# A change to a kernel

A Trainium2 kernel in raw Bass. Each change is traced through the code before it is run; then its result is given, and at the end why.

## The inputs

From the reference program:

~~~python
kernel_name = 'mk_pixart_resid_d1_seqx_r8_116e7c'
~~~

The reference program's inputs, by name, type and shape:

~~~text
x: float32 [8, 128, 256]
ctx_2048: float32 [8, 128, 256]
itok_B_779_1933: int32 [8]
L0_ffn_Wg: float32 [256, 8]
L0_ffn_W1: float32 [8, 256, 352]
L0_ffn_W3: float32 [8, 256, 352]
L0_ffn_W2: float32 [8, 352, 256]
L0_ffn_sw1: float32 [256, 352]
L0_ffn_sw3: float32 [256, 352]
L0_ffn_sw2: float32 [352, 256]
~~~

## The kernel

This version passes the check below. Parts that the changes do not touch are left out, as marked.

~~~python
from contextlib import ExitStack
import concourse.bass as bass
import numpy as np
from concourse import mybir
F32 = mybir.dt.float32
F32R = mybir.dt.float32r
BF16 = mybir.dt.bfloat16
I32 = mybir.dt.int32
U32 = mybir.dt.uint32
ALU = mybir.AluOpType
ACT = mybir.ActivationFunctionType
AX_X = mybir.AxisListType.X
P = 128
B, D = 8, 256
H, HD = 8, 16
NH = B * H
NG = NH // 4
E, C, F = 8, 128, 352
DC = D // P
FC = 3
FL = F - 2 * P
# ... lines 22 to 24 left out
ROWS = 32
NS = 3
NPT = 3
LAG = 7
# ... lines 29 to 31 left out
TURNS = NH // 2
CHUNKS = ((0, 1), (1, 2), (2, 4), (4, 6), (6, B))
EAGER = 2
LATE = {2: 3, 3: 7, 4: 14}
IDENT, TRI, ECOL, NUMBER = 0, P, 2 * P, 2 * P + B * E
OWN, SHIFT = NUMBER + B, NUMBER + B + 2
CONST_COLS = SHIFT + 2
WG = E
S1, S3, S2 = 0, DC * (F + WG), DC * (F + WG) + DC * F
SCOLS = S2 + FC * D
W1, W3, W2 = 0, DC * F, 2 * DC * F
WCOLS = W2 + FC * D
UP_HALVES = ((W1, W3), (W3, W2))
NW = 5
DW = D + 2
NO_TOKEN = 4 * B * P
LOADS = ((0, 1), (1, 2), (2, 4), (4, E))
# ... lines 49 to 55 stand in the diff
TTURN, THI, TLOW = turns(LAG + 10, 10), turns(LAG + 10, 11), turns(LAG + 10, 12)
TAIL = END + 3
# ... lines 58 to 60 left out
MROW = [4 * b + 4 for b in range(B)]
X_USERS = sorted((t, kind, b) for kind, of in (("maxima", MROW), ("output", OUT_TURN), ("back", OUT_BACK),
# ... lines 63 to 69 stand in the diff
    c = np.zeros((P, CONST_COLS), np.float32)
    r = np.arange(P)
    c[r, IDENT + r] = 1.0
# ... lines 73 to 75 left out
    for half in range(2):
# ... lines 77 to 79 left out
def block_kernel(nc, x, ctx_in, lens, wg, w1, w3, w2, sw1, sw3, sw2, consts, out):
    with ExitStack() as es:
        def sb(name, shape, dt):
            return es.enter_context(nc.sbuf_tensor(name, shape, dt))
        def sem(name):
            return es.enter_context(nc.semaphore(name))
        xd_dram = nc.dram_tensor("expert_rows", [E * C, DW], F32, kind="Internal").ap()
        out_rows = out.rearrange("b p d -> (b p) d")
        cst = sb("cst", [P, CONST_COLS], F32)
# ... lines 89 to 99 stand in the diff
        rstd = sb("rstd", [P, B], F32)
# ... lines 101 to 110 left out
        att = sb("att", [P, 2, 2, P], F32)
# ... lines 112 to 116 left out
        x2 = rk
        xhi = sb("xhi", [P, B, DC, P], F32R)
        xlo = sb("xlo", [P, B, DC, P], F32R)
# ... lines 120 to 146 stand in the diff
        ldif = sb("ldif", [P, B, E], F32)
# ... lines 148 to 151 left out
        gate = sb("gate", [P, B], F32)
# ... lines 153 to 155 left out
        cum = sb("cum", [P, B, E], F32)
        pos = sb("pos", [P, B], F32)
        past = sb("past", [P, B], F32)
# ... lines 159 to 168 stand in the diff
        ehi = [ew[:, 0, 0, :], ew[:, 1, 0, :], xhi_flat[:, 0:W2], shi[:, 0:W2]]
        elo = [ew[:, 0, 1, :], ew[:, 1, 1, :], xlo_flat[:, 0:W2], slo[:, 0:W2]]
# ... lines 171 to 178 stand in the diff
        ld_shared = sem("ld_shared")
        ld_w = [sem(f"ld_w{e}") for e in range(E)]
        ld_w2 = [sem(f"ld_w2_{e}") for e in range(E)]
        ld_m = [sem(f"ld_m{i}") for i in range(2)]
        xd_zeroed, xd_sent = sem("xd_zeroed"), sem("xd_sent")
        ld_xe = [sem(f"ld_xe{i}") for i in range(len(LOADS))]
        base_stored, out_sent = sem("base_stored"), sem("out_sent")
        gathered = [sem(f"gathered{e}") for e in range(E)]
        empty_set, numbered = sem("empty_set"), sem("numbered")
        eps_set, ones_set, pad_set, hpad_set = (sem(s) for s in ("eps_set", "ones_set", "pad_set", "hpad_set"))
        cst_copied, len_f, len_ln, len_own = sem("cst_copied"), sem("len_f"), sem("len_ln"), sem("len_own")
        k_eager, k_made, q_eager, q_made = (sem(s) for s in ("k_eager", "k_made", "q_eager", "q_made"))
        q_stats, q_mv, q_ln, q_rstd, q_rs, q_shift = (
            sem(s) for s in ("q_stats", "q_mv", "q_ln", "q_rstd", "q_rs", "q_shift"))
        v_turned, v_copied = sem("v_turned"), sem("v_copied")
        scored, maxed = sem("scored"), sem("maxed")
        nm_turned, nm_row = sem("nm_turned"), sem("nm_row")
        shifted, exped, valued = sem("shifted"), sem("exped"), sem("valued")
        o_copied, o_turned, inverted, scaled, o_back, added = (
            sem(s) for s in ("o_copied", "o_turned", "inverted", "scaled", "o_back", "added"))
        x_stats, x_mv, x_ln, x_rstd, x_shift, x2_made = (
# ... lines 200 to 209 stand in the diff
                             "e_down", "e_out"))
        block = es.enter_context(nc.Block())
# ... lines 212 to 215 left out
        def _(sp):
# ... lines 217 to 219 left out
            def load_maxima(b):
                sp.wait_ge(nm_row, b + 1)
                for half in range(2):
                    sp.dma_start(qz[HD * (1 - half):P:ROWS, b, half, :],
                                 mrow[4 * half:4 * half + 4, b % 2, :]).then_inc(ld_m[b % 2], 16)
            def load_expert(e):
                if e == 0:
# ... lines 227 to 233 stand in the diff
                                 w[e].rearrange("(c p) f -> p c f", p=P)).then_inc(ld_w[e], 16)
                for c in range(FC):
                    rows = P if c < 2 else FL
                    sp.dma_start(down_at[e][c][0:rows], w2[e, c * P:c * P + rows]).then_inc(ld_w2[e], 16)
# ... lines 238 to 254 left out
            for b in range(B):
# ... lines 256 to 258 left out
                if b + 1 == NW:
                    sp.wait_ge(empty_set, 2)
                    sp.dma_start(xd_dram.rearrange("(n p) d -> p n d", p=P),
                                 zero[:].unsqueeze(1).broadcast_to([P, E, DW])).then_inc(xd_zeroed, 16)
# ... lines 263 to 275 stand in the diff
            nc.gpsimd.memset(onesb[:], 1.0).then_inc(ones_set, 1)
            nc.gpsimd.memset(vext[:, :, :, :, HD:], 1.0).then_inc(ones_set, 1)
            def queries(b, half):
# ... lines 279 to 298 left out
            def token_norm(b):
                pool.wait_ge(x_rstd, b + 1)
                nc.gpsimd.tensor_scalar(mrs2[:, b:b + 1], mv2[:, b, 0:1], rstd2[:, b:b + 1], -1.0, ALU.mult,
                                        ALU.mult).then_inc(x_shift, 1)
                pool.wait_ge(x_shift, b + 1)
                nc.gpsimd.tensor_scalar(x2[:, b, 0:D], xs[:, b, :], rstd2[:, b:b + 1], mrs2[:, b:b + 1],
                                        ALU.mult, ALU.add).then_inc(x2_made, 1)
# ... lines 306 to 326 left out
            def send_rows(part):
                a, z = ROUTED[part]
                pool.wait_ge(xd_zeroed, 16)
                pool.wait_ge(x2_made, z)
                pool.wait_ge(numbered, 1)
                pool.wait_ge(route, routed(part, "gate"))
                for b in range(a, z):
                    nc.gpsimd.indirect_dma_start(
                        xd_dram, bass.IndirectOffsetOnAxis(ap=idx_s[:, b:b + 1], axis=0), x2[:, b, :], None,
                        bounds_check=E * C - 1, oob_is_err=False).then_inc(xd_sent, 16)
            def expert_low(e, k):
                a, z = UP_HALVES[k]
# ... lines 339 to 349 stand in the diff
                return bass.IndirectOffsetOnAxis(ap=xe[:, e, D:D + 1].bitcast(U32), axis=0)
            pool.wait_ge(base_stored, 16 * B)
# ... lines 352 to 366 left out
        def _(dve):
# ... lines 368 to 399 left out
            def maximum(n):
# ... lines 401 to 406 left out
                scores_bank = bank[n % (2 * NS) if n < FIRST else n % NS]
                nc.vector.tensor_reduce(nm[:, b % 2, :, place], scores_bank[:].rearrange("p (u c) -> p u c", u=2),
# ... lines 409 to 428 stand in the diff
                dve.wait_ge(x_stats, b + 1)
                nc.vector.bn_aggr(mv2[:, b, :], st2[:, b, :]).then_inc(x_mv, 1)
            def token_norm(b):
                dve.wait_ge(x_rstd, b + 1)
                nc.vector.tensor_scalar(x2[:, b, 0:D], xs[:, b, :], mv2[:, b, 0:1], rstd2[:, b:b + 1],
# ... lines 434 to 449 stand in the diff
                    cand[:, a:z, :].rearrange("p b e -> p (b e)"), ldif[:, a:z, :].rearrange("p b e -> p (b e)"), 0.0,
                    cst[:, ECOL + E * a:ECOL + E * z], ALU.is_ge, ALU.mult).then_inc(route, 1)
                dve.wait_ge(route, routed(part, "cand"))
                nc.vector.tensor_reduce(first[:, a:z], cand[:, a:z, :], AX_X, ALU.max).then_inc(route, 1)
                dve.wait_ge(route, routed(part, "first"))
                nc.vector.tensor_tensor(oh[:, a:z, :], cand[:, a:z, :], first[:, a:z].unsqueeze(2).broadcast_to(wide),
                                        ALU.is_equal).then_inc(route, 1)
            def find_rows(part):
                a, z = ROUTED[part]
                dve.wait_ge(pos_done, part + 1)
                nc.vector.tensor_tensor(cum[:, a:z, :], counts[:, E * a:E * z].rearrange("p (b e) -> p b e", e=E),
                                        oh[:, a:z, :], ALU.mult).then_inc(route, 1)
                dve.wait_ge(route, routed(part, "cum"))
                nc.vector.tensor_reduce(pos[:, a:z], cum[:, a:z, :], AX_X, ALU.add).then_inc(route, 1)
                dve.wait_ge(route, routed(part, "pos"))
                nc.vector.tensor_scalar(past[:, a:z], pos[:, a:z], float(C), float(2 * E * C), ALU.is_gt,
                                        ALU.mult).then_inc(route, 1)
                nc.vector.scalar_tensor_tensor(slot[:, a:z], first[:, a:z], -float(C), pos[:, a:z], ALU.mult,
                                               ALU.add).then_inc(route, 1)
                dve.wait_ge(route, routed(part, "slot"))
                nc.vector.scalar_tensor_tensor(idx_s[:, a:z], slot[:, a:z], float(E * C - 1), past[:, a:z], ALU.add,
                                               ALU.add).then_inc(route, 1)
            def weigh_tokens(part):
                a, z = ROUTED[part]
                dve.wait_ge(route_tanh, 2 * part + 2)
                nc.vector.reciprocal(lrec[:, a:z, :], lden[:, a:z, :]).then_inc(route, 1)
                dve.wait_ge(route, routed(part, "rec"))
                nc.vector.tensor_reduce(lsum[:, a:z], lrec[:, a:z, :], AX_X, ALU.add).then_inc(route, 1)
                dve.wait_ge(route, routed(part, "lsum"))
# ... lines 479 to 487 stand in the diff
                    maximum(2 * t)
# ... lines 489 to 494 left out
                if t == LAG + 2:
                    nc.vector.tensor_copy(trib[:], cst[:, TRI:TRI + P]).then_inc(cst_copied, 1)
                    nc.vector.tensor_copy(x2[:, :, D:D + 1].bitcast(U32),
                                          cst[:, NUMBER:OWN].unsqueeze(2)).then_inc(numbered, 1)
                for i, begin in LATE.items():
                    if t == begin:
                        query_stats(i)
# ... lines 502 to 521 stand in the diff
                dve.wait_ge(ew_hi, 2 * e + k + 1)
                nc.vector.tensor_tensor(elo[e % 4][:, a:z], wup[e][:, a:z], ehi[e % 4][:, a:z].bitcast(F32),
                                        ALU.subtract).then_inc(ew_lo, 1)
            def rows_low(e):
# ... lines 526 to 529 left out
                nc.vector.tensor_tensor(rlo[:, e % 2], rows_bank[:, 0:D], rhi[:, e % 2].bitcast(F32),
                                        ALU.subtract).then_inc(xe_lo, 1)
            def expert_hidden(e):
# ... lines 533 to 539 stand in the diff
                dve.wait_ge(e_down, e + 1)
# ... lines 541 to 572 stand in the diff
            rows_low(1)
# ... lines 574 to 587 left out
        def _(act):
# ... lines 589 to 624 left out
            def copy_output(b):
# ... lines 626 to 628 left out
                nc.scalar.copy(osum[:, b % 2, :], O[:]).then_inc(o_copied, 1)
            def token_rstd(b):
                act.wait_ge(x_mv, b + 1)
                nc.scalar.activation(lnv2[:, b:b + 1], mv2[:, b, 1:2], ACT.Ln, bias=epst[:, 0:1]).then_inc(x_ln, 1)
                act.wait_ge(x_ln, b + 1)
# ... lines 634 to 654 stand in the diff
            eager_keys(1)
            for t in range(TAIL):
# ... lines 657 to 663 left out
                for when, work in ((OUT_COPY, copy_output), (TRSTD, token_rstd)):
                    if t in when:
                        work(when.index(t))
                if 0 <= t - LAG < TURNS:
                    exponentials(2 * (t - LAG))
# ... lines 669 to 693 stand in the diff
                    act.wait_ge(e_up, e - 1)
                rows_bank = ht_bank[e] if e < 2 else y_bank[e % 2]
                nc.scalar.copy(rhi[:, e % 2], rows_bank[:, 0:D]).then_inc(xe_hi, 1)
            def expert_hT(e):
# ... lines 698 to 700 left out
                nc.scalar.copy(hTe[:, e % 2, :], ht_bank[e % 2][:, 0:FC * P]).then_inc(eh_copied, 1)
            def expert_silu(e):
# ... lines 703 to 740 stand in the diff
                expert_silu(e)
                if 1 <= e < E - 2:
                    expert_high(e + 2, 0)
# ... lines 744 to 751 left out
        def _(pe):
            ident = cst[:, IDENT:IDENT + P]
# ... lines 754 to 760 stand in the diff
                for _ in range(n):
                    nc.tensor.matmul(X[:].rearrange("p (n c) -> p n c", c=P), onesb[:],
                                     onesb[:].unsqueeze(1).broadcast_to([P, 4, P]), start=True, stop=True)
# ... lines 764 to 810 left out
            def shifted_scores(n, c):
# ... lines 812 to 818 left out
                mm = nc.tensor.matmul(sc_bank[n % NS][:, c * D:(c + 1) * D], kz[rows, b, half, c * P:(c + 1) * P],
# ... lines 820 to 822 left out
            def weigh_values(m, c):
                b, first = divmod(m, 2)
                pe.wait_ge(exped, 4 * m + 4)
                if m == 0:
                    pe.wait_ge(v_copied, B // 2)
                if first == 0 and b >= 1:
                    pe.wait_ge(o_copied, b)
                for i in range(4):
                    h = HEADS[4 * first + i]
                    g, j = divmod(h, 4)
                    mm = nc.tensor.matmul(O[32 * j:32 * j + 32, g * D:(g + 1) * D], vext[:, b, c, h, :],
                                          pt[:, m % NPT, i, c * D:(c + 1) * D],
                                          start=(c == 0), stop=(c == 1), skip_group_check=True)
                if c == 1:
                    mm.then_inc(valued, 1)
# ... lines 838 to 884 stand in the diff
                if part == 0:
                    pe.wait_ge(ones_set, 2)
                    pe.wait_ge(cst_copied, 1)
                    pe.wait_ge(x_lo, B)
# ... lines 889 to 892 left out
                for b in range(z - 1):
                    n = max(a, b + 1)
                    mm = nc.tensor.matmul(counts[:, E * n:E * z].rearrange("p (b e) -> p b e", e=E),
                                          onesb[:], oh[:, b:b + 1, :].broadcast_to([P, z - n, E]),
                                          start=False, stop=(b == z - 2), skip_group_check=True)
                mm.then_inc(pos_done, 1)
# ... lines 899 to 905 stand in the diff
                if t < LAG and t % 2 == 0:
                    first_half, heads = range(2), range(2 * t, min(2 * t + 4, 2 * LAG))
# ... lines 908 to 927 left out
                for when, work in ((MROW[1:], turn_maxima), (OUT_TURN, turn_output), (OUT_BACK, turn_back),
                                     (TTURN, turn_tokens)):
                    if t in when:
# ... lines 931 to 970 stand in the diff
                for c in range(DC):
# ... lines 972 to 980 stand in the diff
                else:
# ... lines 982 to 986 left out
                for c in range(DC):
# ... lines 988 to 1001 stand in the diff
                    mm = nc.tensor.transpose(ht_bank[e % 2][:, c * P:(c + 1) * P], he[:, e % 2, c * P:(c + 1) * P],
                                             ident)
                mm.then_inc(eh_turned, 1)
            def expert_down(e):
# ... lines 1006 to 1011 left out
                for c in range(FC):
                    rows = P if c < 2 else FL
                    mm = nc.tensor.matmul(y_bank[(e + 1) % 2][:, 0:D], hTe[0:rows, e % 2, c * P:(c + 1) * P],
                                          down_at[e][c][0:rows],
                                          start=(c == 0), stop=(c == FC - 1))
                mm.then_inc(e_down, 1)
            shared_up(1, 0)
            turn_output(B - 1)
# ... lines 1020 to 1047 stand in the diff
                expert_up(e)
                if e >= 2:
# ... lines 1050 to 1057 left out
def kernel(x, ctx_2048, itok_B_779_1933, L0_ffn_Wg, L0_ffn_W1, L0_ffn_W3, L0_ffn_W2, L0_ffn_sw1, L0_ffn_sw3,
# ... lines 1059 to 1067 left out
    for name, a in given.items():
        a = np.ascontiguousarray(a)
        arrays[f"in_{name}"] = a
        args.append(nc.dram_tensor(f"in_{name}", a.shape, mybir.dt.from_np(a.dtype), kind="ExternalInput").ap())
# ... lines 1072 to 1075 left out
~~~

## The check

Each version is built for the chip and then run in the instruction-level simulator with its race detector on. The run must end, and the outputs must be finite and agree with the reference within bounds. A version can fail by a data race, a semaphore race, a deadlock, NaN or inf, wrong values, a read of memory that it has not written, or a refusal by the build. The simulator fills memory that was never written with NaN and refuses most reads of bytes that still belong to an earlier tile.

## Change 1, to the kernel above

~~~diff
--- before.py
+++ after.py
@@ -49,7 +49,7 @@
 END = TURNS + LAG
 def turns(offset, *last):
     return [4 * b + offset for b in range(B - len(last))] + [END + n for n in last]
-WEIGH = [(2 * m + LAG + 3, 2 * m + LAG + 4) for m in range(NG)]
+WEIGH = [(2 * m + LAG + 3, 2 * m + LAG + 4) for m in range(NG - 1)] + [(END, END)]
 OUT_COPY, OUT_TURN, OUT_SCALE = turns(LAG + 6, 3), turns(LAG + 7, 4), turns(LAG + 7, 5)
 OUT_BACK, OUT_ADD, STATS = turns(LAG + 8, 6), turns(LAG + 8, 7), turns(LAG + 8, 7)
 TRSTD, TNORM = turns(LAG + 9, 8), turns(LAG + 9, 9)
@@ -63,7 +63,10 @@
                                                ("tokens", TTURN)) for b, t in enumerate(of))
 ROUTE = ("lmax", "ldif", "cand", "first", "oh", "cum", "pos", "past", "slot", "idx", "rec", "lsum", "ltwo",
          "gate")
-ROUTED = ((0, 3), (3, 6), (6, B))
+ROUTED = ((0, 4), (4, B))
+HALF = B // 2
+UPS = ((0, 2), (0, 0), (0, 1), (1, 2), (1, 0), (1, 1))
+ROWS_OF = (P, P, FL)
 def routed(part, step):
     return part * len(ROUTE) + ROUTE.index(step) + 1
 def constants():
@@ -89,11 +92,7 @@
         trib = sb("trib", [P, P], BF16)
         onesb = sb("onesb", [P, P], BF16)
         xs = sb("xs", [P, B, D], F32)
-        cs = sb("cs", [P, B, D], F32)
         rk = sb("rk", [P, B, DW], F32)
-        qz = sb("qz", [P, B, 2, D], F32)
-        kz = sb("kz", [P, B, 2, D], F32)
-        vext = sb("vext", [P, B, 2, H, 2 * HD], F32)
         st = sb("st", [P, B, 6], F32)
         mv = sb("mv", [P, B, 2], F32)
         lnv = sb("lnv", [P, B], F32)
@@ -120,27 +119,9 @@
         shi = sb("shi", [P, SCOLS], F32R)
         slo = sb("slo", [P, SCOLS], F32R)
         wraw = sb("wraw", [P, NW, SCOLS], F32)
-        qz_flat, kz_flat, vext_flat = (t[:].rearrange(names) for t, names in (
-            (qz, "p b h c -> p (b h c)"), (kz, "p b h c -> p (b h c)"), (vext, "p b c h e -> p (b c h e)")))
         sraw = wraw[:, 0, :]
-        hs = qz_flat[:, 0:B * FC * P].rearrange("p (b f) -> p b f", b=B)
-        he = kz_flat[:, 0:2 * FC * P].rearrange("p (n f) -> p n f", n=2)
-        hTe = kz_flat[:, 2 * FC * P:4 * FC * P].rearrange("p (n f) -> p n f", n=2)
-        cs_flat = cs[:].rearrange("p b d -> p (b d)")
-        kz_free, qz_free, vext_free, cs_free = 4 * FC * P, B * FC * P, E * D, 0
-        wup = [wraw[:, e, 0:W2] for e in range(NW)] + [
-            kz_flat[:, kz_free:kz_free + W2], vext_flat[:, vext_free:vext_free + W2], cs_flat[:, cs_free:cs_free + W2]]
-        down_at = [[wraw[:, e, W2 + c * D:W2 + (c + 1) * D] for c in range(FC)] for e in range(NW)]
-        down_at.append([kz_flat[:, kz_free + W2 + c * D:kz_free + W2 + (c + 1) * D] for c in range(FC)])
-        down_at.append([qz_flat[:, qz_free + c * D:qz_free + (c + 1) * D] for c in range(FC)])
-        down_at.append([cs_flat[:, cs_free + W2:cs_free + W2 + D]] + [
-            vext_flat[:, vext_free + W2 + c * D:vext_free + W2 + (c + 1) * D] for c in range(2)])
-        sig = [cs_flat[:, cs_free + W2 + D:cs_free + W2 + D + F],
-               kz_flat[:, kz_free + W2 + FC * D:kz_free + W2 + FC * D + F]]
         xe = rk
-        hThi = sb("hThi", [P, 2, FC * P], F32R)
-        hTlo = sb("hTlo", [P, 2, FC * P], F32R)
-        res = vext_flat[:, 0:E * D].rearrange("p (e d) -> p e d", e=E)
+        res = xs
         zero = sb("zero", [P, DW], F32)
         lg = sb("lg", [P, B, E], F32)
         lmax = sb("lmax", [P, B], F32)
@@ -159,10 +140,24 @@
         slot = sb("slot", [P, B], F32)
         idx_s = sb("idx_s", [P, B], U32)
         with ExitStack() as attention:
-            pt = attention.enter_context(nc.sbuf_tensor("pt", [P, NPT, 4, 2 * D], F32))
-            osum = attention.enter_context(nc.sbuf_tensor("osum", [P, 2, 2 * D], F32))
+            def attend(name, shape):
+                return attention.enter_context(nc.sbuf_tensor(name, shape, F32))
+            cs = attend("cs", [P, B, D])
+            qz, kz = attend("qz", [P, B, 2, D]), attend("kz", [P, B, 2, D])
+            vext = attend("vext", [P, B, 2, H, 2 * HD])
+            pt = attend("pt", [P, NPT, 4, 2 * D])
+            osum = attend("osum", [P, 2, 2 * D])
+        late = sb("late", [P, 4, 4 * P], F32)
+        sig, lgt = [late[:, i] for i in range(3)], late[:, 3]
+        hThi = sb("hThi", [P, 2, FC, 4 * P], F32R)
+        hTlo = sb("hTlo", [P, 2, FC, 4 * P], F32R)
+        wlate = sb("wlate", [P, E - NW, WCOLS], F32)
         ew = sb("ew", [P, 2, 2, W2], F32R)
-        sb("pad", [P, NPT * 8 * D - 4 * W2], F32)
+        he = sb("he", [P, 2, FC * P], F32)
+        hTe = sb("hTe", [P, 2, FC * P], F32)
+        whole = [wraw[:, e, 0:WCOLS] for e in range(NW)] + [wlate[:, e] for e in range(E - NW)]
+        wup = [w[:, 0:W2] for w in whole]
+        down_at = [[w[:, W2 + c * D:W2 + (c + 1) * D] for c in range(FC)] for w in whole]
         rhi = sb("rhi", [P, 2, D], F32R)
         rlo = sb("rlo", [P, 2, D], F32R)
         xhi_flat, xlo_flat = (t[:].rearrange("p b c t -> p (b c t)") for t in (xhi, xlo))
@@ -171,8 +166,12 @@
         bank = [es.enter_context(nc.psum_tensor(f"bank{i}", [P, 512], F32)) for i in range(8)]
         mx_bank, sc_bank, O, X = bank[0:NS], bank[NS:2 * NS], bank[6], bank[7]
         turned_out, back = X[:].rearrange("p (u h e) -> p u h e", u=2, h=H), X[:, 0:D]
-        u1_bank, u3_bank = (bank[0], bank[3], bank[5]), (bank[1], bank[4], bank[6])
-        ht_bank, y_bank, counts = (bank[2], bank[5]), bank[6:8], bank[7]
+        u1_bank, u3_bank = (bank[0], bank[3], bank[2]), (bank[1], bank[4], bank[5])
+        eu1_bank, eu3_bank = (bank[3], bank[0]), (bank[4], bank[1])
+        ht_bank, y_bank, base_bank = (bank[2], bank[5]), bank[6:8], bank[0:2]
+        counts, logits = bank[6], bank[7][:, 0:B * E].rearrange("p (b e) -> p b e", e=E)
+        last_bank = bank[6]
+        last_out, last_back = last_bank[:].rearrange("p (u h e) -> p u h e", u=2, h=H), last_bank[:, 0:D]
         ld_cst, ld_len = sem("ld_cst"), sem("ld_len")
         ld_ctx = [sem(f"ld_ctx{i}") for i in range(len(CHUNKS))]
         ld_x = [sem(f"ld_x{i}") for i in range(len(CHUNKS))]
@@ -200,10 +199,12 @@
             sem(s) for s in ("x_stats", "x_mv", "x_ln", "x_rstd", "x_shift", "x2_made"))
         x_turned, x_hi, x_lo = sem("x_turned"), sem("x_hi"), sem("x_lo")
         s_hi, s_lo = sem("s_hi"), sem("s_lo")
-        up_done, silu_done, lg_copied, h_made = (sem(s) for s in ("up_done", "silu_done", "lg_copied", "h_made"))
+        up_done, silu_done, lg_copied, lg_turned, h_made = (
+            sem(s) for s in ("up_done", "silu_done", "lg_copied", "lg_turned", "h_made"))
+        lgt_set = sem("lgt_set")
         route, route_tanh, pos_done = sem("route"), sem("route_tanh"), sem("pos_done")
-        h_turned, h_hi, h_lo, down_done, shared_added = (
-            sem(s) for s in ("h_turned", "h_hi", "h_lo", "down_done", "shared_added"))
+        h_hi, h_lo_pool, h_lo, down_done, shared_added = (
+            sem(s) for s in ("h_hi", "h_lo_pool", "h_lo", "down_done", "shared_added"))
         ew_hi, ew_lo, ew_lo_pool = sem("ew_hi"), sem("ew_lo"), sem("ew_lo_pool")
         xe_turned, xe_hi, xe_lo, eh_turned, eh_copied, e_up, e_silu, e_h, e_down, e_out = (
             sem(s) for s in ("xe_turned", "xe_hi", "xe_lo", "eh_turned", "eh_copied", "e_up", "e_silu", "e_h",
@@ -227,7 +228,6 @@
                     sp.wait_ge(s_lo, len(SHARED_PIECES))
                 if e == NW:
                     sp.wait_ge(shifted, NH)
-                if e == NW + 1:
                     sp.wait_ge(valued, NG)
                 for first, w in ((W1, w1), (W3, w3)):
                     sp.dma_start(wup[e][:, first:first + DC * F].rearrange("p (c f) -> p c f", c=DC),
@@ -263,13 +263,17 @@
             load_expert(0)
             for e in range(NW, E):
                 load_expert(e)
+            def store_base(b):
+                sp.wait_ge(shared_added, b + 1)
+                sp.dma_start(out[b], xs[:, b, :]).then_inc(base_stored, 16)
+            for b in range(HALF):
+                store_base(b)
             sp.wait_ge(xd_sent, 16 * B)
             xd = xd_dram.rearrange("(n p) d -> p n d", p=P)
             for i, (a, z) in enumerate(LOADS):
                 sp.dma_start(xe[:, a:z, :], xd[:, a:z, :]).then_inc(ld_xe[i], 16)
-            for b in range(B):
-                sp.wait_ge(shared_added, b + 1)
-                sp.dma_start(out[b], xs[:, b, :]).then_inc(base_stored, 16)
+            for b in range(HALF, B):
+                store_base(b)
         @block.gpsimd
         def _(pool):
             nc.gpsimd.memset(epst[:], EPS).then_inc(eps_set, 1)
@@ -339,11 +343,22 @@
                 pool.wait_ge(ew_hi, 2 * e + k + 1)
                 nc.gpsimd.tensor_tensor(elo[e][:, a:z], wup[e][:, a:z], ehi[e][:, a:z].bitcast(F32),
                                         ALU.subtract).then_inc(ew_lo_pool, 1)
+            def shared_low(k):
+                half, f = UPS[k]
+                rows = ROWS_OF[f]
+                pool.wait_ge(h_hi, k + 1)
+                nc.gpsimd.tensor_tensor(hTlo[0:rows, half, f], sig[k % 3][0:rows], hThi[0:rows, half, f].bitcast(F32),
+                                        ALU.subtract).then_inc(h_lo_pool, 1)
+            pool.wait_ge(v_turned, B // 2)
+            pool.wait_ge(k_eager, 2 * EAGER)
+            pool.wait_ge(k_made, 2 * (B - EAGER))
+            nc.gpsimd.memset(lgt[3 * ROWS:P], 0.0).then_inc(lgt_set, 1)
+            for k in range(3):
+                shared_low(k)
             send_rows(0)
-            send_rows(1)
-            send_rows(2)
             expert_low(0, 0)
             expert_low(0, 1)
+            send_rows(1)
             expert_low(1, 0)
             expert_low(1, 1)
             def number(e):
@@ -409,20 +424,22 @@
                                         AX_X, ALU.max, negate=True).then_inc(maxed, 1)
             def scale_output(b):
                 n = b % 2
+                rows = turned_out if b < B - 1 else last_out
                 dve.wait_ge(o_turned, b + 1)
                 nc.vector.reciprocal(rinv[:, n, :].rearrange("p (u h) -> p u h", u=2),
-                                     turned_out[:, :, :, HD]).then_inc(inverted, 1)
+                                     rows[:, :, :, HD]).then_inc(inverted, 1)
                 dve.wait_ge(inverted, b + 1)
                 if b >= 2:
                     dve.wait_ge(o_back, b - 1)
                 nc.vector.tensor_tensor(
                     att[:, n].rearrange("p u (h d) -> p u h d", h=H),
-                    turned_out[:, :, :, 0:HD],
+                    rows[:, :, :, 0:HD],
                     rinv[:, n, :].rearrange("p (u h) -> p u h", u=2).unsqueeze(3).broadcast_to([P, 2, H, HD]),
                     ALU.mult).then_inc(scaled, 1)
             def add_attention(b):
                 dve.wait_ge(o_back, b + 1)
-                nc.vector.tensor_tensor(xs[:, b, :], back, xs[:, b, :], ALU.add).then_inc(added, 1)
+                nc.vector.tensor_tensor(xs[:, b, :], back if b < B - 1 else last_back, xs[:, b, :],
+                                        ALU.add).then_inc(added, 1)
             def token_stats(b):
                 dve.wait_ge(added, b + 1)
                 nc.vector.bn_stats(st2[:, b, :], xs[:, b, :]).then_inc(x_stats, 1)
@@ -434,16 +451,16 @@
                                         ALU.subtract, ALU.mult).then_inc(x2_made, 1)
             def low_tokens(b):
                 dve.wait_ge(x_hi, b + 1)
-                nc.vector.tensor_tensor(xlo[:, b].rearrange("p c t -> p (c t)"), X[:, 0:D],
+                nc.vector.tensor_tensor(xlo[:, b].rearrange("p c t -> p (c t)"), (X if b < B - 1 else last_bank)[:, 0:D],
                                         xhi[:, b].rearrange("p c t -> p (c t)").bitcast(F32),
                                         ALU.subtract).then_inc(x_lo, 1)
             def choose(part):
                 a, z = ROUTED[part]
                 wide = [P, z - a, E]
-                dve.wait_ge(lg_copied, z)
-                nc.vector.tensor_reduce(lmax[:, a:z], lg[:, a:z, :], AX_X, ALU.max).then_inc(route, 1)
+                dve.wait_ge(lg_turned, part + 1)
+                nc.vector.tensor_reduce(lmax[:, a:z], logits[:, a:z, :], AX_X, ALU.max).then_inc(route, 1)
                 dve.wait_ge(route, routed(part, "lmax"))
-                nc.vector.tensor_tensor(ldif[:, a:z, :], lg[:, a:z, :], lmax[:, a:z].unsqueeze(2).broadcast_to(wide),
+                nc.vector.tensor_tensor(ldif[:, a:z, :], logits[:, a:z, :], lmax[:, a:z].unsqueeze(2).broadcast_to(wide),
                                         ALU.subtract).then_inc(route, 1)
                 dve.wait_ge(route, routed(part, "ldif"))
                 nc.vector.scalar_tensor_tensor(
@@ -479,9 +496,10 @@
                 nc.vector.tensor_scalar(gate[:, a:z], lsum[:, a:z], 2.0, -float(E), ALU.mult, ALU.add).then_inc(route, 1)
                 dve.wait_ge(route, routed(part, "ltwo"))
                 nc.vector.reciprocal(x2[:, a:z, D + 1:DW], gate[:, a:z].unsqueeze(2)).then_inc(route, 1)
-            def shared_hidden(b):
-                dve.wait_ge(silu_done, b + 1)
-                nc.vector.tensor_tensor(hs[:, b, 0:F], u3_bank[b % 3][:, 0:F], sig[b % 2],
+            def shared_hidden(k):
+                rows = ROWS_OF[UPS[k][1]]
+                dve.wait_ge(silu_done, k + 1)
+                nc.vector.tensor_tensor(sig[k % 3][0:rows], u3_bank[k % 3][0:rows, :], sig[k % 3][0:rows],
                                         ALU.mult).then_inc(h_made, 1)
             for t in range(TAIL):
                 if t < TURNS:
@@ -502,20 +520,18 @@
                     if t == begin + 1:
                         query_scales(i)
                 for when, work in ((OUT_SCALE, scale_output), (OUT_ADD, add_attention), (STATS, token_stats),
-                                     (TNORM[B - 2:], token_norm), (TLOW, low_tokens)):
+                                     (TNORM[B - 2:], token_norm), (TLOW[:B - 2], low_tokens)):
                     if t in when:
                         work(when.index(t) + (B - 2 if work is token_norm else 0))
-                if t == END + 1:
-                    dve.wait_ge(shifted, NH)
-                    nc.vector.memset(hs[:, :, F:], 0.0).then_inc(hpad_set, 1)
-                    nc.vector.memset(he[:, :, F:], 0.0).then_inc(hpad_set, 1)
-            def shared_low(b):
-                dve.wait_ge(h_hi, b + 1)
-                nc.vector.tensor_tensor(hTlo[:, b % 2], ht_bank[b % 2][:, 0:FC * P], hThi[:, b % 2].bitcast(F32),
+            def shared_low(k):
+                half, f = UPS[k]
+                rows = ROWS_OF[f]
+                dve.wait_ge(h_hi, k + 1)
+                nc.vector.tensor_tensor(hTlo[0:rows, half, f], sig[k % 3][0:rows], hThi[0:rows, half, f].bitcast(F32),
                                         ALU.subtract).then_inc(h_lo, 1)
             def shared_add(b):
                 dve.wait_ge(down_done, b + 1)
-                nc.vector.tensor_tensor(xs[:, b, :], y_bank[b % 2][:, 0:D], xs[:, b, :],
+                nc.vector.tensor_tensor(xs[:, b, :], base_bank[b % 2][:, 0:D], xs[:, b, :],
                                         ALU.add).then_inc(shared_added, 1)
             def expert_low(e, k):
                 a, z = UP_HALVES[k]
@@ -533,7 +549,7 @@
                 dve.wait_ge(e_silu, e + 1)
                 if e >= 2:
                     dve.wait_ge(eh_turned, e - 1)
-                nc.vector.tensor_tensor(he[:, e % 2, 0:F], u3_bank[e % 2][:, 0:F], sig[e % 2],
+                nc.vector.tensor_tensor(he[:, e % 2, 0:F], eu3_bank[e % 2][:, 0:F], sig[e % 2][:, 0:F],
                                         ALU.mult).then_inc(e_h, 1)
             def expert_out(e):
                 dve.wait_ge(gathered[e], 16)
@@ -541,32 +557,28 @@
                 nc.vector.scalar_tensor_tensor(res[:, e, :], y_bank[(e + 1) % 2][:, 0:D], xe[:, e, D + 1:DW],
                                                res[:, e, :], ALU.mult, ALU.add).then_inc(e_out, 1)
             scale_output(B - 1)
+            nc.vector.memset(he[:, :, F:], 0.0).then_inc(hpad_set, 1)
+            low_tokens(B - 2)
             add_attention(B - 1)
             token_stats(B - 1)
+            token_norm(B - 1)
+            choose(0)
+            low_tokens(B - 1)
             shared_hidden(0)
-            token_norm(B - 1)
             shared_hidden(1)
-            low_tokens(B - 1)
             shared_hidden(2)
-            choose(0)
+            weigh_tokens(0)
+            find_rows(0)
             shared_hidden(3)
-            find_rows(0)
-            weigh_tokens(0)
+            choose(1)
+            shared_low(3)
             shared_hidden(4)
-            shared_hidden(5)
-            choose(1)
-            shared_hidden(6)
             find_rows(1)
             weigh_tokens(1)
-            shared_low(0)
-            shared_hidden(7)
-            choose(2)
-            shared_low(1)
-            find_rows(2)
-            weigh_tokens(2)
-            shared_add(0)
-            for b in range(1, B - 1):
-                shared_low(b + 1)
+            shared_low(4)
+            shared_hidden(5)
+            shared_low(5)
+            for b in range(B - 1):
                 shared_add(b)
             rows_low(0)
             shared_add(B - 1)
@@ -634,21 +646,31 @@
                 nc.scalar.activation(rstd2[:, b:b + 1], lnv2[:, b:b + 1], ACT.Exp, scale=-0.5).then_inc(x_rstd, 1)
             def high_tokens(b):
                 act.wait_ge(x_turned, b + 1)
-                nc.scalar.copy(xhi[:, b].rearrange("p c t -> p (c t)"), X[:, 0:D]).then_inc(x_hi, 1)
+                nc.scalar.copy(xhi[:, b].rearrange("p c t -> p (c t)"),
+                               (X if b < B - 1 else last_bank)[:, 0:D]).then_inc(x_hi, 1)
             def half_tanh(part):
                 a, z = ROUTED[part]
                 act.wait_ge(route, routed(part, "ldif"))
                 nc.scalar.activation(ltan[:, a:z, :], ldif[:, a:z, :], ACT.Tanh, scale=0.5).then_inc(route_tanh, 1)
                 act.wait_ge(route_tanh, 2 * part + 1)
                 nc.scalar.activation(lden[:, a:z, :], ltan[:, a:z, :], ACT.Copy, scale=-1.0, bias=1.0).then_inc(route_tanh, 1)
-            def shared_silu(b):
-                act.wait_ge(up_done, b + 1)
-                if b >= 2:
-                    act.wait_ge(h_made, b - 1)
-                nc.scalar.activation(sig[b % 2], u1_bank[b % 3][:, 0:F], ACT.Silu).then_inc(silu_done, 1)
-            def shared_logits(b):
-                act.wait_ge(up_done, b + 1)
-                nc.scalar.copy(lg[:, b, :], u1_bank[b % 3][:, F:F + E]).then_inc(lg_copied, 1)
+            def shared_silu(k):
+                rows = ROWS_OF[UPS[k][1]]
+                act.wait_ge(up_done, k + 1)
+                if k >= 3:
+                    act.wait_ge(h_lo_pool, k - 2)
+                nc.scalar.activation(sig[k % 3][0:rows], u1_bank[k % 3][0:rows, :], ACT.Silu).then_inc(silu_done, 1)
+            def shared_logits(half):
+                act.wait_ge(up_done, UPS.index((half, 2)) + 1)
+                act.wait_ge(lgt_set, 1)
+                if half:
+                    act.wait_ge(lg_turned, half)
+                nc.scalar.copy(lgt[FL:FL + E], u1_bank[0][FL:FL + E, :]).then_inc(lg_copied, 1)
+            def shared_high(k):
+                half, f = UPS[k]
+                rows = ROWS_OF[f]
+                act.wait_ge(h_made, k + 1)
+                nc.scalar.copy(hThi[0:rows, half, f], sig[k % 3][0:rows]).then_inc(h_hi, 1)
             query_rstd(0)
             eager_keys(0)
             query_rstd(1)
@@ -669,25 +691,18 @@
                     exponentials(2 * (t - LAG) + 1)
                 if t in MROW[1:]:
                     maxima_rows(MROW.index(t))
-                if t in THI:
+                if t in THI[:B - 2]:
                     high_tokens(THI.index(t))
             def expert_high(e, k):
                 a, z = UP_HALVES[k]
                 act.wait_ge(ld_w[e], 32)
                 if e < 2:
-                    act.wait_ge(valued, NG)
-                elif e == 2:
-                    act.wait_ge(up_done, B)
-                elif e == 3:
-                    act.wait_ge(down_done, B)
+                    act.wait_ge(o_turned, B)
+                elif e < 4:
+                    act.wait_ge(up_done, len(UPS))
                 else:
                     act.wait_ge(e_up, e - 3)
                 nc.scalar.copy(ehi[e % 4][:, a:z], wup[e][:, a:z]).then_inc(ew_hi, 1)
-            def shared_high(b):
-                act.wait_ge(h_turned, b + 1)
-                if b >= 2:
-                    act.wait_ge(down_done, b - 1)
-                nc.scalar.copy(hThi[:, b % 2], ht_bank[b % 2][:, 0:FC * P]).then_inc(h_hi, 1)
             def expert_rows(e):
                 act.wait_ge(xe_turned, e + 1)
                 if e >= 2:
@@ -703,38 +718,36 @@
                 act.wait_ge(e_up, e + 1)
                 if e >= 2:
                     act.wait_ge(e_h, e - 1)
-                nc.scalar.activation(sig[e % 2], u1_bank[e % 2][:, 0:F], ACT.Silu).then_inc(e_silu, 1)
+                else:
+                    act.wait_ge(h_lo, 3)
+                nc.scalar.activation(sig[e % 2][:, 0:F], eu1_bank[e % 2][:, 0:F], ACT.Silu).then_inc(e_silu, 1)
             copy_output(B - 1)
-            shared_silu(0)
+            high_tokens(B - 2)
             shared_logits(0)
-            shared_silu(1)
-            shared_logits(1)
-            nc.scalar.preload_act_table_set("natural_log_exp_and_others")
             token_rstd(B - 1)
             nc.scalar.preload_act_table_set("silu_and_others")
+            shared_silu(0)
             high_tokens(B - 1)
+            half_tanh(0)
+            shared_high(0)
+            shared_silu(1)
+            shared_high(1)
             shared_silu(2)
-            shared_logits(2)
+            shared_high(2)
+            expert_high(0, 0)
+            expert_high(0, 1)
+            shared_logits(1)
             shared_silu(3)
-            shared_logits(3)
-            half_tanh(0)
+            shared_high(3)
+            half_tanh(1)
             shared_silu(4)
-            shared_logits(4)
+            shared_high(4)
+            expert_high(1, 0)
             shared_silu(5)
-            shared_logits(5)
-            half_tanh(1)
-            shared_silu(6)
-            shared_logits(6)
-            shared_high(0)
-            shared_silu(7)
-            shared_logits(7)
-            shared_high(1)
-            half_tanh(2)
-            expert_high(0, 0)
-            for b in range(2, B):
-                shared_high(b)
-                if b < 7:
-                    expert_high((b - 1) // 2, (b - 1) % 2)
+            shared_high(5)
+            expert_high(1, 1)
+            expert_high(2, 0)
+            expert_high(2, 1)
             expert_rows(0)
             expert_rows(1)
             for e in range(E):
@@ -754,7 +767,7 @@
             pe.wait_ge(ones_set, 1)
             def x_free(kind, b):
                 n = next(i for i, u in enumerate(X_USERS) if u[1:] == (kind, b))
-                if n:
+                if n and b < B - 1:
                     _, last, k = X_USERS[n - 1]
                     pe.wait_ge({"maxima": nm_row, "output": scaled, "back": added, "tokens": x_lo}[last], k + 1)
             def unread_rows(n):
@@ -838,47 +851,66 @@
             def turn_output(b):
                 pe.wait_ge(o_copied, b + 1)
                 x_free("output", b)
+                to = X if b < B - 1 else last_bank
                 for u in range(2):
                     for g in range(2):
-                        mm = nc.tensor.transpose(X[:, (2 * u + g) * P:(2 * u + g + 1) * P],
+                        mm = nc.tensor.transpose(to[:, (2 * u + g) * P:(2 * u + g + 1) * P],
                                                  osum[:, b % 2, g * D + u * P:g * D + (u + 1) * P], ident)
                 mm.then_inc(o_turned, 1)
             def turn_back(b):
-                x_free("back", b)
+                if b < B - 1:
+                    x_free("back", b)
+                else:
+                    pe.wait_ge(scaled, B)
+                to = back if b < B - 1 else last_back
                 for u in range(2):
-                    mm = nc.tensor.transpose(back[:, u * P:(u + 1) * P], att[:, b % 2, u, :], ident)
+                    mm = nc.tensor.transpose(to[:, u * P:(u + 1) * P], att[:, b % 2, u, :], ident)
                 mm.then_inc(o_back, 1)
             def turn_tokens(b):
                 pe.wait_ge(x2_made, b + 1)
-                x_free("tokens", b)
+                if b < B - 1:
+                    x_free("tokens", b)
+                else:
+                    pe.wait_ge(added, B)
+                to = X if b < B - 1 else last_bank
                 for c in range(DC):
-                    mm = nc.tensor.transpose(X[:, c * P:(c + 1) * P], x2[:, b, c * P:(c + 1) * P], ident)
+                    mm = nc.tensor.transpose(to[:, c * P:(c + 1) * P], x2[:, b, c * P:(c + 1) * P], ident)
                 mm.then_inc(x_turned, 1)
             def weights(t, base, width, c, n):
                 return t[:, base + c * width:base + c * width + n]
-            def shared_up(b, c):
+            def shared_up(k, c):
+                half, f = UPS[k]
                 if c == 0:
-                    pe.wait_ge(x_lo, b + 1)
-                    if b == 0:
+                    pe.wait_ge(x_lo, HALF * (half + 1))
+                    if k == 0:
                         pe.wait_ge(maxed, NH)
                         pe.wait_ge(s_lo, len(SHARED_PIECES))
-                    if b == 1:
+                    if k == 1:
                         pe.wait_ge(exped, NH)
-                    if b == 2:
-                        pe.wait_ge(o_copied, B)
-                    if b >= 3:
-                        pe.wait_ge(h_made, b - 2)
-                        pe.wait_ge(lg_copied, b - 2)
-                u1, u3 = u1_bank[b % 3][:, 0:F + WG], u3_bank[b % 3][:, 0:F]
+                    if k >= 3:
+                        pe.wait_ge(h_made, k - 2)
+                    if k == 3:
+                        pe.wait_ge(lg_copied, 1)
+                n1, n3 = ROWS_OF[f] + (WG if f == 2 else 0), ROWS_OF[f]
+                u1, u3 = (of[k % 3][0:n, :].rearrange("p (b t) -> p b t", b=HALF)
+                          for of, n in ((u1_bank, n1), (u3_bank, n3)))
                 for xpart, parts in ((xhi, (shi, slo)), (xlo, (shi,))):
+                    tokens = xpart[:, HALF * half:HALF * (half + 1), c, :]
                     for part in parts:
                         a, z = (c == 0 and xpart is xhi and part is shi), (c == DC - 1 and xpart is xlo)
-                        nc.tensor.matmul(u1, xpart[:, b, c, :], weights(part, S1, F + WG, c, F + WG), start=a, stop=z,
-                                         skip_group_check=True)
-                        mm = nc.tensor.matmul(u3, xpart[:, b, c, :], weights(part, S3, F, c, F), start=a, stop=z,
-                                              skip_group_check=True)
+                        nc.tensor.matmul(u1, weights(part, S1 + f * P, F + WG, c, n1), tokens, start=a, stop=z)
+                        mm = nc.tensor.matmul(u3, weights(part, S3 + f * P, F, c, n3), tokens, start=a, stop=z)
                 if c == DC - 1:
                     mm.then_inc(up_done, 1)
+            def turn_logits(half):
+                pe.wait_ge(lg_copied, half + 1)
+                if half == 0:
+                    pe.wait_ge(x_lo, B - 1)
+                for b in range(HALF):
+                    mm = nc.tensor.matmul(logits[:, HALF * half + b, :], lgt[3 * ROWS:P, b * P:(b + 1) * P],
+                                          cst[3 * ROWS:P, IDENT + 3 * ROWS:IDENT + 3 * ROWS + E], start=True,
+                                          stop=True)
+                mm.then_inc(lg_turned, 1)
             def count_tokens(part):
                 a, z = ROUTED[part]
                 pe.wait_ge(route, routed(part, "oh"))
@@ -899,7 +931,7 @@
             for t in range(TAIL):
                 if t == END + 1:
                     shared_up(0, 1)
-                for m in range(NG):
+                for m in range(NG - 1):
                     for c in range(2):
                         if t == WEIGH[m][c]:
                             weigh_values(m, c)
@@ -931,40 +963,32 @@
                         work(when.index(t) + (1 if work is turn_maxima else 0))
                 if t == END:
                     shared_up(0, 0)
-            def turn_hidden(b):
-                pe.wait_ge(h_made, b + 1)
+                    weigh_values(NG - 1, 0)
+                    weigh_values(NG - 1, 1)
+            def shared_down(b):
+                half, j = divmod(b, HALF)
                 if b == 0:
-                    pe.wait_ge(hpad_set, 1)
-                if b == 1:
-                    pe.wait_ge(h_made, 6)
-                    pe.wait_ge(lg_copied, 6)
-                if b >= 2:
-                    pe.wait_ge(h_lo, b - 1)
-                for c in range(FC):
-                    mm = nc.tensor.transpose(ht_bank[b % 2][:, c * P:(c + 1) * P], hs[:, b, c * P:(c + 1) * P], ident)
-                mm.then_inc(h_turned, 1)
-            def shared_down(b):
-                pe.wait_ge(h_lo, b + 1)
-                if b == 0:
-                    pe.wait_ge(h_made, 6)
-                    pe.wait_ge(lg_copied, 6)
-                if b == 1:
-                    pe.wait_ge(route, routed(len(ROUTED) - 1, "cum"))
+                    pe.wait_ge(h_lo_pool, 3)
+                    pe.wait_ge(h_made, 4)
+                    pe.wait_ge(lg_copied, 2)
+                if b == HALF:
+                    pe.wait_ge(h_lo, 3)
                 if b >= 2:
                     pe.wait_ge(shared_added, b - 1)
                 k = 0
-                for c in range(FC):
+                for f in range(FC):
+                    rows = ROWS_OF[f]
                     for hpart, part in ((hThi, shi), (hThi, slo), (hTlo, shi)):
-                        mm = nc.tensor.matmul(y_bank[b % 2][:, 0:D], hpart[:, b % 2, c * P:(c + 1) * P],
-                                              weights(part, S2, D, c, D), start=(k == 0), stop=(k == 3 * FC - 1))
+                        mm = nc.tensor.matmul(base_bank[b % 2][:, 0:D], hpart[0:rows, half, f, j * P:(j + 1) * P],
+                                              part[0:rows, S2 + f * D:S2 + (f + 1) * D],
+                                              start=(k == 0), stop=(k == 3 * FC - 1))
                         k += 1
                 mm.then_inc(down_done, 1)
             def turn_rows(e):
                 pe.wait_ge(ld_xe[next(i for i, (a, z) in enumerate(LOADS) if a <= e < z)], 16)
-                if e < 2:
-                    pe.wait_ge(h_lo, B - 1 + e)
-                elif e < 4:
-                    pe.wait_ge(shared_added, B - 3 + e)
+                if e == 0:
+                    pe.wait_ge(h_made, len(UPS))
+                    pe.wait_ge(route, routed(len(ROUTED) - 1, "gate"))
                 if e >= 5:
                     pe.wait_ge(e_out, e - 4)
                 rows_bank = ht_bank[e] if e < 2 else y_bank[e % 2]
@@ -972,9 +996,8 @@
                     mm = nc.tensor.transpose(rows_bank[:, c * P:(c + 1) * P], xe[:, e, c * P:(c + 1) * P], ident)
                 mm.then_inc(xe_turned, 1)
             def expert_up(e):
-                if e == 0:
-                    pe.wait_ge(h_made, B)
-                    pe.wait_ge(lg_copied, B)
+                if e == 1:
+                    pe.wait_ge(shared_added, B)
                 pe.wait_ge(xe_lo, e + 1)
                 if e < 2:
                     pe.wait_ge(ew_lo_pool, 2 * (e + 1))
@@ -988,14 +1011,14 @@
                     for k, (rows, part) in enumerate(passes):
                         a, z = (c == 0 and k == 0), (c == DC - 1 and k == len(passes) - 1)
                         lhs = rows[:, c * P:(c + 1) * P]
-                        nc.tensor.matmul(u1_bank[e % 2][:, 0:F], lhs, weights(part, W1, F, c, F), start=a, stop=z)
-                        mm = nc.tensor.matmul(u3_bank[e % 2][:, 0:F], lhs, weights(part, W3, F, c, F),
+                        nc.tensor.matmul(eu1_bank[e % 2][:, 0:F], lhs, weights(part, W1, F, c, F), start=a, stop=z)
+                        mm = nc.tensor.matmul(eu3_bank[e % 2][:, 0:F], lhs, weights(part, W3, F, c, F),
                                               start=a, stop=z)
                 mm.then_inc(e_up, 1)
             def turn_expert_hidden(e):
                 pe.wait_ge(e_h, e + 1)
                 if e == 0:
-                    pe.wait_ge(hpad_set, 2)
+                    pe.wait_ge(hpad_set, 1)
                 if e >= 2:
                     pe.wait_ge(eh_copied, e - 1)
                 for c in range(FC):
@@ -1020,28 +1043,21 @@
             shared_up(1, 1)
             turn_back(B - 1)
             shared_up(2, 0)
+            turn_logits(0)
             shared_up(2, 1)
             turn_tokens(B - 1)
-            for b in range(3, 6):
-                for c in range(DC):
-                    shared_up(b, c)
-                if b == 4:
-                    count_tokens(0)
-            for c in range(DC):
-                shared_up(6, c)
-            turn_hidden(0)
+            shared_up(3, 0)
+            count_tokens(0)
+            shared_up(3, 1)
+            shared_up(4, 0)
+            turn_logits(1)
+            shared_up(4, 1)
+            shared_up(5, 0)
             count_tokens(1)
-            for c in range(DC):
-                shared_up(7, c)
-            turn_hidden(1)
-            shared_down(0)
-            count_tokens(2)
-            turn_hidden(2)
-            for b in range(1, B):
+            shared_up(5, 1)
+            for b in range(B):
                 shared_down(b)
-                if b + 2 < B:
-                    turn_hidden(b + 2)
-                if b == B - 2:
+                if b == B - 1:
                     turn_rows(0)
             turn_rows(1)
             for e in range(E):
~~~

### Trace

1. The hunks, in order.
 - `WEIGH`: group 15 moves from turns (40, 41) to END = 39.
 - Constants: `ROUTED` becomes ((0,4),(4,8)); `HALF`, `UPS` and `ROWS_OF` are new; `ROUTE` stays as context.
 - SBUF: cs, qz, kz and vext join pt and osum in the closed scope; late, hThi, hTlo, wlate, ew, he and hTe follow; res becomes xs.
 - PSUM: new roles for banks 0-7, among them last_bank and counts on 6 and logits on 7.
 - Semaphores: lg_turned, lgt_set and h_lo_pool come in, h_turned goes.
 - SP: the valued wait moves to e == NW, and the base stores are split.
 - Pool: memset of lgt, shared_low(0..2), and new places for send_rows.
 - DVE: last_bank variants, logits read from PSUM, shared_hidden by k, and a new tail order.
 - ACT: transposed silu, high and logits, and a new tail order.
 - PE: last_bank turns, transposed shared_up, turn_logits, shared_down, turn_rows, expert_up on the eu banks.

2. Space. The closed scope held pt 24576 + osum 4096 = 28672 bytes, beside 57344 permanent bytes for cs, qz, kz, vext and 6144 for the old hThi and hTlo. What came after the scope was 22528 + 2048 + 4096 = 28672, so the changed part was 92160 bytes. Now the scope is 86016, and what follows is 8192 + 12288 + 12288 + 26112 + 22528 + 3072 + 3072 + 4096 = 91648. The total shrinks by 512 bytes.

3. Reused bytes. Late lies on cs, hThi on qz, hTlo on qz and kz, wlate on kz, vext and the first 1536 bytes of pt, ew on pt, he on pt's end and osum. Can wlate land early? `load_expert(NW)` waits for `shifted` 64 and `valued` 16, after the last kz, vext and pt reads. The ew writes wait `o_turned` 8, and PE issued the value matmuls before that. The he memset follows scale_output(7), which waited on `o_turned` 8. hThi is written after `h_made` 1, which follows up_done 1, and PE passed `exped` 64 in weigh_values(15) before that. These reuses are ordered.

4. Transposed shared_up. k=0 is (0,2): n1 = 104, the weight columns are 256..359, the moving operand is [128, 4, 128], and the output is bank0[0:104, 512]. That is one full bank. k=0 uses banks 0 and 1 after `maxed` 64; k=1 uses 3 and 4 after `exped` 64; k=2 uses 2 and 5 under the same waits. k=3 returns to bank 0 after `h_made` 1 and `lg_copied` 1. k=5 waits `h_made` 3. No bank is rewritten before its readers.

5. Logits. ACT copies bank0[96:104] to lgt[96:104] after `lgt_set`, so rows 104..127 are zero rather than unwritten. turn_logits uses partitions 96..127 and identity columns 96..103: out[t, e] = lgt[96+e, t]. Bank 7 was X; `x_lo` 7 covers its last token reader. turn_logits(1) comes after count_tokens(0), which waits for oh of part 0, so choose(0) has finished its logits reads.

6. Bank 6 at the end: turn_output(7) after `o_copied` 8, turn_back(7) after `scaled` 8, turn_tokens(7) after `added` 8, counts after `x_lo` 8. A closed chain.

7. sig reuse. silu(3) waits `h_lo_pool` 1, from Pool's shared_low(0), which waited `h_hi` 1. The three Pool calls precede send_rows(0), so a blocked send cannot starve them. Expert silu waits `h_lo` 3.

8. DVE tail order, with the route counter. `routed(0, step)` is the index plus 1: lmax 1, ldif 2, cand 3, first 4, oh 5, cum 6, pos 7, past 8, slot 9, idx 10, rec 11, lsum 12, ltwo 13, gate 14. The tuple was not reordered. The old tail ran choose(0), find_rows(0), weigh_tokens(0). The new one runs `choose(0)`, low_tokens(7), hidden(0..2), then `weigh_tokens(0)` and only after it `find_rows(0)`.

9. Does DVE reach that call? choose(0) needs lg_turned 1, which PE gives after lg_copied 1 and x_lo 7; ACT's shared_logits(0) and DVE's low_tokens(6) both come earlier. low_tokens(7) needs high_tokens(7), which follows silu(0) and turn_tokens(7); PE gets there through shared_up(2,1) without waiting on h_made. hidden(0..2) need up_done 1..3, and ACT's shared_high(0) and (1) between them need only h_made 1 and 2. half_tanh(0) needs route 2. So DVE arrives.

10. The counter at that call. choose(0) makes five increments: route = 5. `dve.wait_ge(route_tanh, 2 * part + 2)` wants 2 and half_tanh(0) gives 2. `nc.vector.reciprocal(lrec...).then_inc(route, 1)` gives route = 6. Next comes `dve.wait_ge(route, routed(part, "rec"))`, that is, 11. Could another engine supply the missing five? choose makes 5, find_rows makes 5 (cum, pos, past, slot, idx) and weigh_tokens makes 4 (rec, lsum, ltwo, gate); together these are the 14 names, all on DVE. The printed ACT and Pool lines only wait on route, and half_tanh increments route_tanh. find_rows(0) sits behind this wait in DVE's own stream, so route stays at 6 for ever.

11. What follows the stop. shared_hidden(3) never issues, so h_made stays at 3. ACT stops at shared_high(3), PE at shared_down(0) at the latest, and Pool in send_rows(0) at `routed(0, "gate")` = 14. Part 1 has find_rows before weigh_tokens, so only part 0 is misordered.

12. Weighing. The memory reuse and bank changes traced above are ordered by their waits, and the new operands looked legal. Some Pool, PE and ACT lines are left out, so an unseen race stays slightly possible. The route wait for 11 at a count of 6 is met on every schedule and nothing printed can satisfy it. The forecast is that the run stops with DVE blocked in weigh_tokens(0): a deadlock.

Verdict before the run: it deadlocks (chance of passing: 3 in 100).

### Result

The version failed with a data race.

~~~text
PsumBankConflict: PSUM bank conflict (core 0): PE WRITE(bank7) and the earlier DVE READ(bank7) both use PSUM bank 7, partitions 0-31, and nothing orders them: the earlier instruction is DVE instruction #123 and engine PE is only synchronized with DVE instructions through #122.
Prior Instruction I-642 : DVE TensorTensor wait:S[o_back]>=5 out=[dt.float32@xs_set+1024:[[2048, 128], [1, 256]]] in=[dt.float32@bank7_set:[[512, 128], [1, 256]], dt.float32@xs_set+1024:[[2048, 128], [1, 256]]] op=AluOpType.add  update:S[added]++1
Current Instruction I-2003 :  PE Matmult wait:S[maxed]>=64 out=[dt.float32@bank7_set:[[512, 8], [1, 128]]] in=[dt.float32@cst_set:[[332, 128], [1, 128]], dt.float32@nm_set+16:[[32, 128], [1, 8]]] start_tensor_calc=True stop_tensor_calc=True is_transpose=True tile_size=(128, 32) tile_position=(0, 0) 
~~~

## Trying a fix

The message names a PE transpose of nm into bank 7, whose printed wait is `maxed` 64. That is the maxima turn of b = 7, at turn MROW[7] = 32. The earlier reader is DVE's add_attention(4), which waits for `o_back` 5 and raises `added` to 5. In X_USERS, ("back", 4) at turn 31 directly precedes ("maxima", 7), so x_free used to wait for `added` 5. The changed line `if n and b < B - 1:` drops that wait, although only the output turn of b = 7 moved to last_bank. A repair must restore it for maxima and keep the output exemption; x_free serves both. Step 10 also holds: with weigh_tokens(0) before find_rows(0), `route` is 6 at a wait for 11. Swapping the two calls cures that and keeps ROUTE valid for both parts.

~~~diff
--- before.py
+++ after.py
@@ -568,6 +568,6 @@
             shared_hidden(1)
             shared_hidden(2)
+            find_rows(0)
             weigh_tokens(0)
-            find_rows(0)
             shared_hidden(3)
             choose(1)
@@ -768,5 +768,5 @@
             def x_free(kind, b):
                 n = next(i for i, u in enumerate(X_USERS) if u[1:] == (kind, b))
-                if n and b < B - 1:
+                if n and (kind == "maxima" or b < B - 1):
                     _, last, k = X_USERS[n - 1]
                     pe.wait_ge({"maxima": nm_row, "output": scaled, "back": added, "tokens": x_lo}[last], k + 1)
~~~

PE again waits for `added` 5 before the last maxima turn, an increment DVE reaches without that turn. After the swap, choose(0) and find_rows(0) bring `route` to 10 and the reciprocal to 11. find_rows(0) now holds DVE for `pos_done` 1, but PE's count_tokens(0) needs only `x_lo` 8, `h_made` 1 and `lg_copied` 1, all earlier. No space changes. The remaining risk is a hidden fault in the reused bytes or left-out lines; a pass is likely. Chance of passing: 80 in 100.

The patched version failed with a data race.

~~~text
RaceCondition: Serialization hazard (Pool instruction with Q7 core 6 writing SBUF partitions 96-111 then Pool instruction with Q7 core 0 writing SBUF partitions 96-111): the earlier instruction is Pool instruction #61 and engine Pool is only synchronized with Pool instructions through #60 when the current instruction issues; two Q7 cores both reading, or both writing, the same 16 SBUF partitions at the same time can corrupt data and hang the Pool engine (seen on trn2 hardware). Make the Pool engine wait for the earlier instruction's completion before it issues the current one.
Earlier instruction:
[cut]
~~~

### A second try, on top of the first

The bank 7 conflict is gone, and a later fault that it hid now shows; the run says nothing yet of the route swap. The message is cut after "Earlier instruction:", so neither instruction is printed. Q7 cores are counted from the operand's start partition, so only an operand starting at 96 gives core 0 partitions 96-111. Among the printed Pool lines, that is the change's `nc.gpsimd.memset(lgt[3 * ROWS:P], 0.0)`. Pool instruction #61, likely a full-width one, writes them with core 6. The waits on `v_turned`, `k_eager` and `k_made` do not cover it. A repair can wait for #61 or keep each partition on its own core. Starting the memset at partition 0 is a sure cure. The printed shared_low calls already start at 0.

~~~diff
--- before.py
+++ after.py
@@ -353,5 +353,5 @@
             pool.wait_ge(k_eager, 2 * EAGER)
             pool.wait_ge(k_made, 2 * (B - EAGER))
-            nc.gpsimd.memset(lgt[3 * ROWS:P], 0.0).then_inc(lgt_set, 1)
+            nc.gpsimd.memset(lgt[0:P], 0.0).then_inc(lgt_set, 1)
             for k in range(3):
                 shared_low(k)
~~~

A memset from partition 0 gives partitions 96-111 to core 6, the core that wrote them in #61, so that pair no longer conflicts. Rows 0 to 95 of `lgt` hold nothing that is read; they lie on old `cs` bytes, whose printed waits cover every partition. Sizes and counts stay. The cut message leaves some doubt about which instruction was meant, and the tail after this point, with the swapped calls, has not yet been confirmed by a run. Chance of passing: 77 in 100.

The patched version passed the check.

The pass confirms the three edits together; none was tested alone, and the patched version was not run on a chip. The gate and swap cure their faults; starting the memset at 0 cures the third, giving up only its narrow write. A Pool wait on #61 would also serve. The message is cut, so taking the memset as the later instruction is an inference from the printed lines, and which instruction #61 is stays unknown. That the waits before the memset also cover the `cs` bytes in rows 0 to 95 rests partly on left-out lines. "only the output turn" is false: back and token turns moved too. "needs only" omits `routed(part, "oh")`, `ones_set` and `cst_copied`.

## Why change 1 failed

Before the change, `x_free` ordered every turn written to X after the previous reader of X. The new gate tests the batch alone, while what frees a turn from that wait is its move to `last_bank`, and the last maxima turn did not move.

The Trainium skill's PSUM page gives the rule: TensorE writing while VectorE reads one bank and quadrant raises `PSUM_COLLISION`, with mostly wrong data for the reader. On hardware the error can be raised and the sum can be wrong when the two overlap.

The second race follows another rule, which its message states: two Q7 cores must not both read, or both write, the same 16 partitions at the same time, so Pool must wait for the earlier instruction to complete. Program order on Pool does not supply that wait. The memset of `lgt` is new in the change, and the message shows Pool synchronized only through #60, so the waits in front of the memset do not cover #61.

The trace in hindsight. No step visited the gate in `x_free`. Step 1 covers it only as "last_bank turns", step 6 follows only batch 7's turns on bank 6, and step 12 then calls the traced bank changes ordered. It was assumed that `b < B - 1` touched only calls moved to bank 6.

Listing the callers by kind would have shown otherwise. `MROW[1:], turn_maxima` stands in the printed PE loop, `X_USERS` holds "maxima" for every b, and the wait table is printed in the hunk.

Step 5 looked at the memset of `lgt` for unwritten rows, not for which Q7 cores write them. Its start at `3 * ROWS` was the sign to look for.

The fault of steps 8 to 10 recounts correctly. It was likely a real hang behind the races, though no run showed it alone; the patched version does not have it. Step 12's forecast that the run stops with DVE blocked is false, because the check stopped it earlier, at the bank 7 conflict.

To carry over. When a shared wait helper gains a condition on an index, list every kind that calls it with that index and check, for each one still on the old PSUM bank, which wait orders it after the previous reader. When two Pool compute instructions start at different partitions and no wait orders them, count the Q7 cores of each from its own start, and check whether different cores read, or write, the same 16 partitions.
